# First version of a gated two-relation graph layer with residual and layer norm, written with hand-placed semaphores, software-pipelined engine loops and a byte-packed adjacency transpose

A Trainium2 kernel in raw Bass, reviewed for correctness before it was run.

## The reference

~~~python
import numpy as np
import jax
import jax.numpy as jnp
def _softmax(x, axis=-1):
    return jax.nn.softmax(x, axis=axis)
def _gelu(x):
    return jax.nn.gelu(x, approximate=True)
def _silu(x):
    return jax.nn.silu(x)
def _sigmoid(x):
    return jax.nn.sigmoid(x)
def _layernorm(x, axis=-1, eps=1e-05):
    m = jnp.mean(x, axis=axis, keepdims=True)
    v = jnp.var(x, axis=axis, keepdims=True)
    return (x - m) / jnp.sqrt(v + eps)
def _scatter_add(tgt, idx, src, axis=0):
    return tgt.at[idx].add(src)
def _segment_sum(src, seg, n):
    return jax.ops.segment_sum(src, seg, n)
kernel_name = 'mk_adj_resnorm_d1_adj_r2_a66e38'
def setup_inputs(seed: int=0):
    np.random.seed(seed)
    _w = jnp.asarray
    def _rec_inputs():
        import jax
        import jax.numpy as jnp
        _gk = jax.random.key(seed)
        x = -0.0005963 + 1.001 * jax.random.normal(jax.random.fold_in(_gk, 1), (2048, 256), jnp.float32)
        _w = (1.0 + jnp.arange(2048, dtype=jnp.float32)) ** (-0.5)
        _w = _w / _w.mean()
        _pij = jnp.clip(0.0078125 * _w[:, None] * _w[None, :], 0.0, 1.0)
        _a = jax.random.uniform(jax.random.fold_in(_gk, 2), (2048, 2048)) < _pij
        _af = _a.astype(jnp.float32)
        adj = _af
        return (x, adj)
    x, adj = _rec_inputs()
    def _L0_gnn_setup():
        import jax, jax.numpy as jnp
        import numpy as np
        N = 3072
        D_IN = 256
        D_OUT = 256
        DENSITY = 0.005
        key = jax.random.key(seed)
        ks = jax.random.split(key, 12)
        x = jax.random.normal(ks[0], (N, D_IN), dtype=jnp.float32)
        adj_a = (jax.random.uniform(ks[1], (N, N)) < DENSITY).astype(jnp.float32)
        adj_b = (jax.random.uniform(ks[2], (N, N)) < DENSITY).astype(jnp.float32)
        W_sa = jax.random.normal(ks[3], (D_IN, D_OUT), dtype=jnp.float32) * (1.414 / np.sqrt(D_IN + D_OUT))
        a_sa = jax.random.normal(ks[4], (1, 2 * D_OUT), dtype=jnp.float32) * (1.414 / np.sqrt(1 + 2 * D_OUT))
        stdv = 1.0 / np.sqrt(D_OUT)
        W_gcnb = jax.random.uniform(ks[5], (D_IN, D_OUT), minval=-stdv, maxval=stdv, dtype=jnp.float32)
        b_gcnb = jax.random.uniform(ks[6], (D_OUT,), minval=-stdv, maxval=stdv, dtype=jnp.float32)
        s = 1.0 / np.sqrt(2 * D_IN)
        Wa = jax.random.uniform(ks[7], (1, 2 * D_IN), minval=-s, maxval=s, dtype=jnp.float32)
        ba = jax.random.uniform(ks[8], (1,), minval=-s, maxval=s, dtype=jnp.float32)
        Wb = jax.random.uniform(ks[9], (1, 2 * D_IN), minval=-s, maxval=s, dtype=jnp.float32)
        bb = jax.random.uniform(ks[10], (1,), minval=-s, maxval=s, dtype=jnp.float32)
        return {'x': x, 'adj_a': adj_a, 'adj_b': adj_b, 'W_sa': W_sa, 'a_sa': a_sa, 'W_gcnb': W_gcnb, 'b_gcnb': b_gcnb, 'Wa': Wa, 'ba': ba, 'Wb': Wb, 'bb': bb}
    _L0_gnn_all = _L0_gnn_setup()
    _L0_gnn_in = {k: v for k, v in _L0_gnn_all.items() if k in ('W_sa', 'a_sa', 'W_gcnb', 'b_gcnb', 'Wa', 'ba', 'Wb', 'bb')}
    del _L0_gnn_all
    return {'x': x, 'adj': adj, 'L0_gnn_W_sa': _L0_gnn_in['W_sa'], 'L0_gnn_a_sa': _L0_gnn_in['a_sa'], 'L0_gnn_W_gcnb': _L0_gnn_in['W_gcnb'], 'L0_gnn_b_gcnb': _L0_gnn_in['b_gcnb'], 'L0_gnn_Wa': _L0_gnn_in['Wa'], 'L0_gnn_ba': _L0_gnn_in['ba'], 'L0_gnn_Wb': _L0_gnn_in['Wb'], 'L0_gnn_bb': _L0_gnn_in['bb']}
def reference(x, adj, L0_gnn_W_sa, L0_gnn_a_sa, L0_gnn_W_gcnb, L0_gnn_b_gcnb, L0_gnn_Wa, L0_gnn_ba, L0_gnn_Wb, L0_gnn_bb):
    import jax
    import jax.numpy as jnp
    def _L0_gnn_ref(x, adj_a, adj_b, W_sa, a_sa, W_gcnb, b_gcnb, Wa, ba, Wb, bb):
        import jax, jax.numpy as jnp
        import numpy as np
        N = 3072
        D_IN = 256
        D_OUT = 256
        DENSITY = 0.005
        type_sum_a = adj_a @ x
        type_sum_b = adj_b @ x
        attn_a = jax.nn.sigmoid(jnp.concatenate([type_sum_a, x], axis=1) @ Wa.T + ba)
        attn_b = jax.nn.sigmoid(jnp.concatenate([type_sum_b, x], axis=1) @ Wb.T + bb)
        h = x @ W_sa
        Hd = h.shape[1]
        s_left = h @ a_sa[0, :Hd]
        s_right = h @ a_sa[0, Hd:]
        scores = s_left[:, None] + s_right[None, :]
        e = jnp.where(adj_a != 0, jnp.exp(-jax.nn.leaky_relu(scores, 0.01)), 0.0)
        attn = e / (jnp.sum(e, axis=1, keepdims=True) + 1e-05)
        x_a = attn @ h
        x_b = adj_b @ (x @ W_gcnb) + b_gcnb
        return jax.nn.sigmoid(attn_a * x_a + attn_b * x_b)
    x = _layernorm(x + _L0_gnn_ref(x, adj, adj, L0_gnn_W_sa, L0_gnn_a_sa, L0_gnn_W_gcnb, L0_gnn_b_gcnb, L0_gnn_Wa, L0_gnn_ba, L0_gnn_Wb, L0_gnn_bb), axis=-1)
    return x
_drawn_inputs = setup_inputs
def setup_inputs(seed=0):
    import zlib
    import numpy as np
    out = dict(_drawn_inputs(seed))
    spreads = {}
    factors = {'L0_gnn_a_sa': 3.375, 'L0_gnn_b_gcnb': 8.0, 'L0_gnn_Wa': 3.152}
    for name, (base, spread) in spreads.items():
        noise = np.random.default_rng([zlib.crc32(name.encode()), seed]).standard_normal(out[name].shape)
        drawn = base * np.exp(spread * noise) if base else spread * noise
        out[name] = jnp.asarray(drawn.astype(out[name].dtype))
    for name, factor in factors.items():
        out[name] = (out[name] * factor).astype(out[name].dtype)
    return out
~~~

## The kernel

A first version; none has passed the check yet.

The kernel projects x once, folding the attention vectors and gate weights into extra matmul columns. It then takes sixteen tiles of 128 destination rows through attention sums, neighbour sums, gates, residual and layer norm. The adjacency is packed to bytes holding 1 or 2, transposed four bytes per fp32 word, and decoded to 0 or 1. The softmax numerator is factored as exp(-0.01z)·min(exp(-0.99z), 1), so only the clipped part is computed per edge. Every engine runs its own two-slot pipeline, ordered entirely by semaphores.

~~~python
import concourse.bass as bass
from concourse import mybir
from contextlib import ExitStack
def gated_two_relation_gnn_kernel(
    nc: bass.Bass,
    x: bass.AP,
    adj: bass.AP,
    W_sa: bass.AP,
    a_sa: bass.AP,
    W_g: bass.AP,
    b_g: bass.AP,
    Wa: bass.AP,
    ba: bass.AP,
    Wb: bass.AP,
    bb: bass.AP,
    out: bass.AP,
):
    fp32 = mybir.dt.float32
    f32r = mybir.dt.float32r
    u8 = mybir.dt.uint8
    ALU = mybir.AluOpType
    ACT = mybir.ActivationFunctionType
    AX = mybir.AxisListType
    P = 128
    N, D = x.shape
    NT = N // P
    NC = D // P
    PACK = 4
    NB = NT // PACK
    EW = D + 2
    MW = D + 2
    GW = D + 4
    SLOPE = 0.01
    EPS_DEN, EPS_LN = 1e-05, 1e-05
    x_v = x.rearrange("(b p q) d -> p b (q d)", b=NB, q=PACK)
    adj_v = adj.rearrange("(b p q) j -> b q p j", b=NB, q=PACK)
    out_v = out.rearrange("(b p q) d -> b q p d", b=NB, q=PACK)
    ctx = ExitStack()
    with ctx:
        def sb(name, shape, dt=fp32):
            return ctx.enter_context(nc.sbuf_tensor(name, shape, dt))
        def pb(name):
            return ctx.enter_context(nc.psum_tensor(name, [P, 512], fp32))
        def sem(name):
            return ctx.enter_context(nc.semaphore(name))
        xs = sb("xs", [P, NT, D])
        wsa = sb("wsa", [P, NC, EW])
        wg = sb("wg", [P, NC, GW])
        a_bc = sb("a_bc", [P, 2, D])
        bg_bc = sb("bg_bc", [P, D])
        gate_bias = sb("gate_bias", [P, 2])
        adj_in = sb("adj_in", [P, 2, N])
        ident = sb("ident", [P, P])
        ones = sb("ones", [P, P])
        eps = sb("eps", [P, 1])
        minus_half = sb("minus_half", [P, 1])
        x_slot = sb("x_slot", [P, 2, D])
        xT = sb("xT", [P, 2, NC, P])
        hD = sb("hD", [P, NT, EW])
        xw_hi = sb("xw_hi", [P, NT, MW], f32r)
        xw_lo = sb("xw_lo", [P, NT, MW], f32r)
        s_rl = sb("s_rl", [P, NT, 2])
        dc = sb("dc", [P, NT, 2])
        gate_own = sb("gate_own", [P, NT, 2])
        wprod = sb("wprod", [P, 2 * NC, D])
        sl_sq = sb("sl_sq", [P, 2, P])
        sl_bc = sb("sl_bc", [P, NT, P])
        mask8 = sb("mask8", [P, 2, N], u8)
        maskT = sb("maskT", [P, 2, NT, P], f32r)
        su = sb("su", [P, NT, P])
        sg = sb("sg", [P, NT, P])
        eT = sb("eT", [P, 2, NT, P])
        gz = sb("gz", [P, 2])
        gt = sb("gt", [P, 2])
        gate = sb("gate", [P, 2])
        den = sb("den", [P, 1])
        rden = sb("rden", [P, 1])
        coef = sb("coef", [P, 1])
        xb_bias = sb("xb_bias", [P, D])
        xb_gated = sb("xb_gated", [P, D])
        mix = sb("mix", [P, D])
        tmix = sb("tmix", [P, D])
        res = sb("res", [P, D])
        stats = sb("stats", [P, 6])
        mean_var = sb("mean_var", [P, 2])
        var_eps = sb("var_eps", [P, 1])
        rstd = sb("rstd", [P, 1])
        y = sb("y", [P, 2, D])
        pT = [pb("pT0"), pb("pT1")]
        pE = [pb("pE0"), pb("pE1")]
        pM = [pb("pM0"), pb("pM1")]
        pS = [pb("pS0"), pb("pS1")]
        x_in = [sem(f"x_in{b}") for b in range(NB)]
        w_in = sem("w_in")
        small_in = sem("small_in")
        adj_arrived = [sem("adj_arrived0"), sem("adj_arrived1")]
        zeros_set = sem("zeros_set")
        const = sem("const")
        wprod_done = sem("wprod_done")
        wcol_done = sem("wcol_done")
        x_slot_full = sem("x_slot_full")
        xT_made = sem("xT_made")
        xT_copied = sem("xT_copied")
        proj_done = sem("proj_done")
        dc_done = sem("dc_done")
        hi_done = sem("hi_done")
        sq_done = sem("sq_done")
        pE_read = sem("pE_read")
        pM_read = sem("pM_read")
        hD_col_done = sem("hD_col_done")
        slT_made = sem("slT_made")
        sl_bc_done = sem("sl_bc_done")
        encoded = sem("encoded")
        maskT_made = sem("maskT_made")
        decoded = sem("decoded")
        su_done = sem("su_done")
        sg_done = sem("sg_done")
        eT_done = sem("eT_done")
        sums_done = sem("sums_done")
        gz_done = sem("gz_done")
        gt_done = sem("gt_done")
        gate_done = sem("gate_done")
        den_done = sem("den_done")
        rden_done = sem("rden_done")
        coef_done = sem("coef_done")
        xb_bias_done = sem("xb_bias_done")
        xb_gated_done = sem("xb_gated_done")
        mix_done = sem("mix_done")
        tmix_done = sem("tmix_done")
        res_done = sem("res_done")
        stats_done = sem("stats_done")
        var_done = sem("var_done")
        var_eps_done = sem("var_eps_done")
        rstd_done = sem("rstd_done")
        y_done = sem("y_done")
        y_out = [sem("y_out0"), sem("y_out1")]
        block = ctx.enter_context(nc.Block())
        def steps(eng, first, last, body):
            pairs = (last - first) // 2
            if pairs > 1:
                with eng.Fori(0, pairs) as r:
                    for t in (first, first + 1):
                        body(r * 2 + t, t % 2, r + t // 2)
            else:
                for t in range(first, first + 2 * pairs):
                    body(t, t % 2, t // 2)
            if (last - first) % 2:
                body(last - 1, (last - 1) % 2, (last - 1) // 2)
        def from_tile(t, n):
            return not isinstance(t, int) or t >= n
        @block.sync
        def _(sp):
            for b in range(NB):
                sp.dma_start(xs[:, PACK * b:PACK * (b + 1), :].rearrange("p q d -> p (q d)"),
                             x_v[:, b, :]).then_inc(x_in[b], 16)
            def load(b, q):
                sp.dma_start(adj_in[:, q % 2, :], adj_v[b, q]).then_inc(adj_arrived[q % 2], 16)
            def store(b, q):
                sp.wait_ge(y_done, b * PACK + (q + 1))
                sp.dma_start(out_v[b, q], y[:, q % 2, :]).then_inc(y_out[q % 2], 16)
            load(0, 0)
            load(0, 1)
            for q in range(2, PACK):
                sp.wait_ge(encoded, q - 1)
                load(0, q)
            with sp.Fori(0, NB - 1) as b:
                for q in range(PACK):
                    sp.wait_ge(encoded, b * PACK + (q + PACK - 1))
                    load(b + 1, q)
                    store(b, q)
            for q in range(PACK):
                store(NB - 1, q)
            for slot in range(2):
                sp.wait_ge(y_out[slot], 16 * (NT // 2))
        @block.gpsimd
        def _(pool):
            nc.gpsimd.memset(ident[:], 0.0).then_inc(zeros_set, 1)
            pool.wait_ge(zeros_set, 1)
            nc.gpsimd.affine_select(out=ident[:], in_=ident[:], compare_op=ALU.not_equal, fill=1.0,
                                    base=0, pattern=[[-1, P]], channel_multiplier=1).then_inc(const, 1)
            nc.gpsimd.memset(ones[:], 1.0).then_inc(const, 1)
            nc.gpsimd.memset(eps[:], EPS_LN).then_inc(const, 1)
            nc.gpsimd.memset(minus_half[:], -0.5).then_inc(const, 1)
            nc.gpsimd.memset(hD[:, :, D + 1], 0.0).then_inc(const, 1)
            def fill_slot(k, slot, _):
                if from_tile(k, 2):
                    pool.wait_ge(xT_made, k - 1)
                nc.gpsimd.tensor_copy(x_slot[:, slot, :], xs[:, k, :]).then_inc(x_slot_full, 1)
            for b in range(NB):
                pool.wait_ge(x_in[b], 16)
                if b == 0:
                    fill_slot(0, 0, 0)
                    fill_slot(1, 1, 0)
                    steps(pool, 2, PACK, fill_slot)
                else:
                    steps(pool, PACK * b, PACK * (b + 1), fill_slot)
            def inverse_deviation(t, *_):
                pool.wait_ge(var_done, t + 1)
                nc.gpsimd.tensor_tensor(var_eps[:], mean_var[:, 1:2], eps[:], ALU.add).then_inc(var_eps_done, 1)
                pool.wait_ge(var_eps_done, t + 1)
                nc.gpsimd.tensor_tensor(rstd[:], var_eps[:], minus_half[:], ALU.pow).then_inc(rstd_done, 1)
            pool.wait_ge(const, 5)
            steps(pool, 0, NT, inverse_deviation)
        @block.scalar
        def _(act):
            act.dma_start(wsa[:, :, 0:D], W_sa.rearrange("(c p) n -> p c n", p=P)).then_inc(w_in, 16)
            act.dma_start(a_bc[:].rearrange("p s n -> p (s n)"), a_sa.to_broadcast([P, 2 * D])).then_inc(w_in, 16)
            act.dma_start(wg[:, :, 0:D], W_g.rearrange("(c p) n -> p c n", p=P)).then_inc(w_in, 16)
            with nc.allow_non_contiguous_dma(reason="columns of 128 weights"):
                for n, w in enumerate((Wa, Wb)):
                    for half in range(2):
                        col = D + 2 * half + n
                        act.dma_start(wg[:, :, col], w[0, half * D:(half + 1) * D].rearrange("(c p) -> p c", p=P)
                                      ).then_inc(w_in, 16)
            act.dma_start(bg_bc[:], b_g.rearrange("(o n) -> o n", o=1).to_broadcast([P, D])).then_inc(small_in, 16)
            act.dma_start(gate_bias[:, 0:1], ba.rearrange("(o n) -> o n", o=1).to_broadcast([P, 1])).then_inc(small_in, 16)
            act.dma_start(gate_bias[:, 1:2], bb.rearrange("(o n) -> o n", o=1).to_broadcast([P, 1])).then_inc(small_in, 16)
            def projected(k, slot, _):
                act.wait_ge(proj_done, k + 1)
                nc.scalar.activation(dc[:, k, :], pE[slot][:, D:D + 2], ACT.Exp, scale=-SLOPE).then_inc(dc_done, 1)
                nc.scalar.activation(xw_hi[:, k, :], pM[slot][:, 0:MW], ACT.Copy).then_inc(hi_done, 1)
            def keep_sl(k, slot, _):
                act.wait_ge(slT_made, k + 1)
                nc.scalar.activation(sl_bc[:, k, :], pS[slot][:, 0:P], ACT.Copy).then_inc(sl_bc_done, 1)
            def projected_and_keep(k, slot, half):
                projected(k, slot, half)
                keep_sl(k - 1, 1 - slot, half)
            projected(0, 0, 0)
            steps(act, 1, NT, projected_and_keep)
            keep_sl(NT - 1, 1, 0)
            def decode(t, slot):
                act.wait_ge(maskT_made, t + 1)
                if from_tile(t, 2):
                    act.wait_ge(sums_done, t - 1)
                nc.scalar.activation(
                    maskT[:, slot].rearrange("p (b q) i -> p b q i", q=PACK),
                    pT[slot][:, :].bitcast(u8).rearrange("p (b i q) -> p b q i", b=NB, q=PACK),
                    ACT.Copy, bias=-1.0).then_inc(decoded, 1)
            def exponentials(t):
                act.wait_ge(su_done, t + 1)
                if from_tile(t, 1):
                    act.wait_ge(eT_done, t)
                nc.scalar.activation(sg[:].rearrange("p k i -> p (k i)"), su[:].rearrange("p k i -> p (k i)"),
                                     ACT.Exp, scale=SLOPE - 1.0).then_inc(sg_done, 1)
            def gates(t):
                act.wait_ge(gz_done, t + 1)
                nc.scalar.activation(gt[:], gz[:], ACT.Tanh, scale=0.5).then_inc(gt_done, 1)
            def squash(t):
                act.wait_ge(mix_done, t + 1)
                nc.scalar.activation(tmix[:], mix[:], ACT.Tanh, scale=0.5).then_inc(tmix_done, 1)
            decode(0, 0)
            exponentials(0)
            decode(1, 1)
            exponentials(1)
            def beside_sums(t, slot, _):
                decode(t + 1, 1 - slot)
                gates(t - 1)
                exponentials(t + 1)
                squash(t - 1)
            steps(act, 1, NT - 1, beside_sums)
            for t in (NT - 2, NT - 1):
                gates(t)
                squash(t)
        @block.vector
        def _(dve):
            dve.wait_ge(w_in, 16 * 7)
            n = 0
            for c in range(NC):
                for side, col in ((1, D), (0, D + 1)):
                    nc.vector.tensor_tensor(wprod[:, n, :], wsa[:, c, 0:D], a_bc[:, side, :], ALU.mult).then_inc(wprod_done, 1)
                    n += 1
                    dve.wait_ge(wprod_done, n)
                    nc.vector.reduce_sum(wsa[:, c, col:col + 1], wprod[:, n - 1, :], axis=AX.X).then_inc(wcol_done, 1)
            def copy_xT(k, slot):
                dve.wait_ge(xT_made, k + 1)
                if from_tile(k, 2):
                    dve.wait_ge(proj_done, k - 1)
                nc.vector.tensor_copy(xT[:, slot].rearrange("p c i -> p (c i)"), pT[slot][:, 0:D]).then_inc(xT_copied, 1)
            def projected(k, slot):
                dve.wait_ge(dc_done, k + 1)
                if from_tile(k, 2):
                    dve.wait_ge(slT_made, k - 1)
                nc.vector.tensor_scalar(sl_sq[:, slot, :], ones[:], pE[slot][:, D + 1:D + 2], None,
                                        ALU.mult).then_inc(sq_done, 1)
                nc.vector.tensor_scalar(hD[:, k, 0:D], pE[slot][:, 0:D], dc[:, k, 0:1], None, ALU.mult)
                nc.vector.tensor_copy(s_rl[:, k, :], pE[slot][:, D:D + 2]).then_inc(pE_read, 1)
                dve.wait_ge(hi_done, k + 1)
                nc.vector.tensor_tensor(xw_lo[:, k, :], pM[slot][:, 0:MW], xw_hi[:, k, :].bitcast(fp32), ALU.subtract)
                nc.vector.tensor_tensor(gate_own[:, k, :], pM[slot][:, MW:GW], gate_bias[:], ALU.add).then_inc(pM_read, 1)
            def copy_and_projected(k, slot, _):
                copy_xT(k + 1, 1 - slot)
                projected(k, slot)
            def encode(t, slot, half):
                dve.wait_ge(adj_arrived[slot], half * 16 + 16)
                if from_tile(t, 2):
                    dve.wait_ge(maskT_made, t - 1)
                nc.vector.tensor_scalar(mask8[:, slot, :], adj_in[:, slot, :], 0.0, 1.0,
                                        ALU.not_equal, ALU.add).then_inc(encoded, 1)
            dve.wait_ge(const, 5)
            dve.wait_ge(small_in, 48)
            copy_xT(0, 0)
            copy_and_projected(0, 0, 0)
            copy_and_projected(1, 1, 0)
            steps(dve, 2, NT // 2, copy_and_projected)
            encode(0, 0, 0)
            steps(dve, NT // 2, NT - 1, copy_and_projected)
            encode(1, 1, 0)
            projected(NT - 1, 1)
            nc.vector.tensor_copy(hD[:, :, D], dc[:, :, 0]).then_inc(hD_col_done, 1)
            dve.wait_ge(pE_read, NT)
            dve.wait_ge(pM_read, NT)
            dve.wait_ge(sl_bc_done, NT)
            def add_s(t):
                if from_tile(t, 1):
                    dve.wait_ge(sg_done, t)
                nc.vector.tensor_tensor(su[:], sl_bc[:, t, :].unsqueeze(1).to_broadcast([P, NT, P]),
                                        s_rl[:, :, 0].unsqueeze(2).to_broadcast([P, NT, P]), ALU.add).then_inc(su_done, 1)
            def weigh(t, slot):
                dve.wait_ge(sg_done, t + 1)
                dve.wait_ge(decoded, t + 1)
                if from_tile(t, 2):
                    dve.wait_ge(sums_done, t - 1)
                flat = "p k i -> p (k i)"
                nc.vector.scalar_tensor_tensor(eT[:, slot].rearrange(flat), sg[:].rearrange(flat), 1.0,
                                               maskT[:, slot].bitcast(fp32).rearrange(flat),
                                               ALU.min, ALU.mult).then_inc(eT_done, 1)
            def gate_logits(t, slot):
                dve.wait_ge(sums_done, t + 1)
                nc.vector.tensor_tensor(gz[:], pM[slot][:, D:D + 2], gate_own[:, t, :], ALU.add).then_inc(gz_done, 1)
                nc.vector.tensor_scalar(den[:], pE[slot][:, D:D + 1], dc[:, t, 1:2], EPS_DEN,
                                        ALU.mult, ALU.add).then_inc(den_done, 1)
                dve.wait_ge(den_done, t + 1)
                nc.vector.reciprocal(rden[:], den[:]).then_inc(rden_done, 1)
            def mix_sums(t, slot):
                dve.wait_ge(gt_done, t + 1)
                nc.vector.tensor_scalar(gate[:], gt[:], 0.5, 0.5, ALU.mult, ALU.add).then_inc(gate_done, 1)
                dve.wait_ge(gate_done, t + 1)
                dve.wait_ge(rden_done, t + 1)
                nc.vector.tensor_scalar(coef[:], gate[:, 0:1], dc[:, t, 1:2], rden[:, 0:1],
                                        ALU.mult, ALU.mult).then_inc(coef_done, 1)
                nc.vector.tensor_scalar(xb_bias[:], bg_bc[:], gate[:, 1:2], None, ALU.mult).then_inc(xb_bias_done, 1)
                dve.wait_ge(xb_bias_done, t + 1)
                nc.vector.scalar_tensor_tensor(xb_gated[:], pM[slot][:, 0:D], gate[:, 1:2], xb_bias[:],
                                               ALU.mult, ALU.add).then_inc(xb_gated_done, 1)
                dve.wait_ge(coef_done, t + 1)
                dve.wait_ge(xb_gated_done, t + 1)
                nc.vector.scalar_tensor_tensor(mix[:], pE[slot][:, 0:D], coef[:, 0:1], xb_gated[:],
                                               ALU.mult, ALU.add).then_inc(mix_done, 1)
            def residual(t):
                dve.wait_ge(tmix_done, t + 1)
                nc.vector.scalar_tensor_tensor(res[:], tmix[:], 0.5, xs[:, t, :], ALU.mult, ALU.add).then_inc(res_done, 1)
                dve.wait_ge(res_done, t + 1)
                nc.vector.bn_stats(stats[:], res[:]).then_inc(stats_done, 1)
            def variance(t):
                nc.vector.bn_aggr(mean_var[:], stats[:]).then_inc(var_done, 1)
            def normalise(t, slot, half):
                dve.wait_ge(rstd_done, t + 1)
                if from_tile(t, 2):
                    dve.wait_ge(y_out[slot], half * 16)
                nc.vector.tensor_scalar(y[:, slot, :], res[:], mean_var[:, 0:1], rstd[:, 0:1],
                                        ALU.subtract, ALU.mult).then_inc(y_done, 1)
            add_s(0)
            weigh(0, 0)
            add_s(1)
            encode(2, 0, 1)
            weigh(1, 1)
            def beside_sums(t, slot, half):
                add_s(t + 1)
                if from_tile(t, 2):
                    normalise(t - 2, slot, half - 1)
                gate_logits(t - 1, 1 - slot)
                mix_sums(t - 1, 1 - slot)
                if not isinstance(t, int) or t + 2 < NT:
                    encode(t + 2, slot, half + 1)
                residual(t - 1)
                dve.wait_ge(stats_done, t)
                weigh(t + 1, 1 - slot)
                variance(t - 1)
            for t in (1, 2, 3):
                beside_sums(t, t % 2, t // 2)
            steps(dve, 4, NT - 2, beside_sums)
            beside_sums(NT - 2, 0, NT // 2 - 1)
            normalise(NT - 3, 1, NT // 2 - 2)
            for t in (NT - 2, NT - 1):
                gate_logits(t, t % 2)
                mix_sums(t, t % 2)
                residual(t)
                dve.wait_ge(stats_done, t + 1)
                variance(t)
                normalise(t, t % 2, t // 2)
        @block.tensor
        def _(pe):
            def transpose_x(k, slot):
                pe.wait_ge(x_slot_full, k + 1)
                if from_tile(k, 2):
                    pe.wait_ge(xT_copied, k - 1)
                for c in range(NC):
                    last = nc.tensor.transpose(pT[slot][:, c * P:(c + 1) * P], x_slot[:, slot, c * P:(c + 1) * P], ident[:])
                last.then_inc(xT_made, 1)
            def project(k, slot):
                pe.wait_ge(xT_copied, k + 1)
                if from_tile(k, 2):
                    pe.wait_ge(pE_read, k - 1)
                    pe.wait_ge(pM_read, k - 1)
                for c in range(NC):
                    nc.tensor.matmul(pE[slot][:, 0:EW], xT[:, slot, c, :], wsa[:, c, :], start=c == 0, stop=c == NC - 1)
                for c in range(NC):
                    last = nc.tensor.matmul(pM[slot][:, 0:GW], xT[:, slot, c, :], wg[:, c, :],
                                            start=c == 0, stop=c == NC - 1)
                last.then_inc(proj_done, 1)
            def transpose_sl(k, slot):
                pe.wait_ge(sq_done, k + 1)
                if from_tile(k, 2):
                    pe.wait_ge(sl_bc_done, k - 1)
                nc.tensor.transpose(pS[slot][:, 0:P], sl_sq[:, slot, :], ident[:]).then_inc(slT_made, 1)
            def all_three(k, slot, _):
                transpose_x(k + 1, 1 - slot)
                project(k, slot)
                transpose_sl(k - 1, 1 - slot)
            pe.wait_ge(const, 5)
            transpose_x(0, 0)
            transpose_x(1, 1)
            pe.wait_ge(w_in, 16 * 7)
            pe.wait_ge(wcol_done, 2 * NC)
            project(0, 0)
            all_three(1, 1, 0)
            all_three(2, 0, 1)
            steps(pe, 3, NT - 1, all_three)
            project(NT - 1, 1)
            transpose_sl(NT - 2, 0)
            transpose_sl(NT - 1, 1)
            def transpose_mask(t, slot):
                pe.wait_ge(encoded, t + 1)
                if from_tile(t, 2):
                    pe.wait_ge(decoded, t - 1)
                words = mask8[:, slot, :].bitcast(fp32)
                for b in range(NB):
                    last = nc.tensor.transpose(pT[slot][:, b * P:(b + 1) * P], words[:, b * P:(b + 1) * P], ident[:])
                last.then_inc(maskT_made, 1)
            def sums(t, slot):
                pe.wait_ge(decoded, t + 1)
                pe.wait_ge(eT_done, t + 1)
                if from_tile(t, 2):
                    pe.wait_ge(mix_done, t - 1)
                for k in range(NT):
                    ends = dict(start=k == 0, stop=k == NT - 1)
                    nc.tensor.matmul(pE[slot][:, 0:EW], eT[:, slot, k, :], hD[:, k, :], **ends)
                    nc.tensor.matmul(pM[slot][:, 0:MW], maskT[:, slot, k, :], xw_hi[:, k, :], start=k == 0, stop=False)
                    last = nc.tensor.matmul(pM[slot][:, 0:MW], maskT[:, slot, k, :], xw_lo[:, k, :],
                                            start=False, stop=k == NT - 1)
                last.then_inc(sums_done, 1)
            pe.wait_ge(xT_copied, NT)
            transpose_mask(0, 0)
            transpose_mask(1, 1)
            pe.wait_ge(hD_col_done, 1)
            pe.wait_ge(hi_done, NT)
            pe.wait_ge(pM_read, NT)
            sums(0, 0)
            def transposes_and_sums(t, slot, _):
                transpose_mask(t + 1, 1 - slot)
                sums(t, slot)
            steps(pe, 1, NT - 1, transposes_and_sums)
            sums(NT - 1, 1)
_INS = ['x', 'adj', 'L0_gnn_W_sa', 'L0_gnn_a_sa', 'L0_gnn_W_gcnb', 'L0_gnn_b_gcnb', 'L0_gnn_Wa', 'L0_gnn_ba',
        'L0_gnn_Wb', 'L0_gnn_bb']
_OUT_SHAPE, _OUT_DTYPE = (2048, 256), 'float32'
def kernel(**inputs):
    import numpy as _np
    import concourse.bacc as _bacc
    from concourse import mybir as _mybir
    from concourse.bass_utils import run_bass_kernel_spmd as _run
    nc = _bacc.Bacc("TRN2", target_bir_lowering=False, num_devices=1)
    arrays, args = {}, []
    for name in _INS:
        a = _np.ascontiguousarray(inputs[name])
        arrays[f"in_{name}_dram"] = a
        args.append(nc.dram_tensor(f"in_{name}_dram", a.shape, _mybir.dt.from_np(a.dtype), kind="ExternalInput").ap())
    args.append(nc.dram_tensor("out_dram", _OUT_SHAPE, _mybir.dt.from_np(_np.dtype(_OUT_DTYPE)),
                               kind="ExternalOutput").ap())
    gated_two_relation_gnn_kernel(nc, *args)
    r = _run(nc, [arrays], core_ids=[0])
    return r.results[0]["out_dram"]
~~~

## The check

The check is the build for the chip, then a run in the instruction-level simulator with its race detector on. The run must end, and the outputs must be finite and agree with the reference within bounds. The ways it can end:

A. it passes
B. a data race: two accesses to the same memory (SBUF, PSUM or DRAM) that nothing orders, a PSUM bank conflict among them
C. a semaphore race: a wait that different increments can meet, or an increment or clear that is not ordered with a wait and can change what the wait sees
D. deadlock or hang: instructions wait on each other for ever, whether the build finds the cycle, the simulator stops, or the run times out
E. NaN or inf turns up in an output or on the way
F. wrong values: finite, but they differ from the reference by more than the check allows
G. a read of memory that was never written or still holds another tile's data, or an access out of bounds
H. the build refuses the kernel: no space, an operand or instruction that the hardware rules do not allow, or a check of the builder such as low-precision accumulation
I. the chip stops the program with an error

## The review, before the run

**Layouts.** Tile t = 4b+q holds rows 512b+4p+q, in both `x_v` and `adj_v`. Word 128b+p of a mask row holds columns 512b+4p+0..3. After the word transpose, partition p therefore carries node tile (b,q), which is what the `"p (b i q) -> p b q i"` read delivers. Bytes of 1 or 2 give fp32 exponent fields of 2 or 4, so no word is subnormal or NaN. Reading u8 from PSUM is legal, since the Trainium skill's PSUM page restricts only narrow writes.

**Projection phase.** `transpose_x` waits `xT_copied >= k-1`, `copy_xT` waits `proj_done >= k-1`, and `project` waits `pE_read` and `pM_read >= k-1`. Each matches a two-slot reuse. DVE touches pE only after `dc_done` and pM only after `hi_done`, so ACT and DVE never read one bank together. `w_in` is 7×16 = 112, `small_in` is 48, `const` is 5 and `wcol_done` is 4. All of these waits ask for the total.

**Phase change.** The mask transposes into pT wait `xT_copied >= 16`. `sums(0)` waits `hD_col_done`, `hi_done` and `pM_read`. The hD and pE accesses precede the `hD_col_done` copy in DVE order.

**Main loop, slot reuse.**
- maskT: `decode(t)` waits `sums_done >= t-1`. That sum itself waited for `eT_done`, so the reader in `weigh` is covered.
- eT: `weigh` waits `sums_done >= t-1`.
- pE and pM: `sums` waits `mix_done >= t-1`, and mix is the last PSUM reader.
- su and sg alternate through `sg_done` and `eT_done`.
- mask8 waits `maskT_made >= t-1`.

**Same-engine hazards.** The Vector engine page says program order does not protect a read after a write. wprod, den, gate, xb_bias, coef, res and stats all have explicit waits. mean_var is covered through `rstd_done`. The overwrite of res after `normalise(t-2)` is ordered through mix, ACT and `tmix_done`.

**Loads and stores.** Load T waits `encoded >= T-1`. In the loop this is 4b+q+3 for T = 4b+4+q, so one load per slot semaphore is in flight. `encode(6, 0, 3)` waits 64, which is four loads. `normalise(12, 0, 6)` waits 96, which is six stores. SP finally waits 128 on each `y_out`.

**Deadlock.** In beside_sums(t), DVE needs sums(t-1), gates(t-1) and decode(t+1). decode(t+1) needs encode(t+1), which ran in the previous trip. Load t+2 sits behind store(t-3), whose `normalise` also ran in the previous trip. The peeled ends meet: ACT ends its loop with decode(15), PE ends with sums(15), and DVE finishes tiles 13, 14 and 15 by hand.

**Loop peeling.** Register tiles make `from_tile` true. The smallest such case is sums(1), which waits `mix_done >= 0` and is harmless.

**Space and initialisation.** About 165 KiB per partition is used, with exactly eight PSUM banks and under 60 semaphores. wsa columns D and D+1, wg columns D to D+3, and hD columns D and D+1 are all written before use.

**Numerics.** s_left and s_right each have spread near 3.4, so |z| stays near 25 and `sg` does not overflow. The mask is exact in float32r, and the hi/lo split restores precision in xw. Replacing the sigmoid by 0.5·tanh drops a constant that layer norm removes. An empty row gives 1e5 × 0, which is finite.

**Least trusted.** The decode, `ACT.Copy, bias=-1.0` on a bitcast PSUM view, would leave masks of 1 and 2 if Copy ignored its bias. Next come builder questions: register-indexed pointer scalars such as `dc[:, t, 1:2]`, a PSUM pointer scalar for `sl_sq`, `ALU.pow` in a GpSimd `tensor_tensor`, and float32r operands 258 wide. Nothing in the code shows any of them failing. The Vector engine page's account of scalars reads a [P, 1] operand per partition, and the PSUM page counts pointer scalars outside its one-input limit.

Chances: A 0.60, B 0.07, C 0.03, D 0.05, E 0.02, F 0.07, G 0.03, H 0.12, I 0.01.

Forecast: A

## The result

The version passed the check.

## Why

No earlier try and no run with a part left out is shown. The pass gives the outcome; the reasons below are read from the code, and every slip described is not run.

**Main-loop order between DVE and ACT.** In one trip the DVE code order is `add_s(t + 1)`, `normalise(t - 2, ...)`, `gate_logits(t - 1, ...)`, `mix_sums(t - 1, ...)`, `encode`, `residual(t - 1)`, `weigh(t + 1, ...)`, `variance(t - 1)`. The ACT order is `decode(t + 1, ...)`, `gates(t - 1)`, `exponentials(t + 1)`, `squash(t - 1)`. Each ACT step finds its DVE producer earlier in the DVE list or in an older trip, and the reverse holds too.

A slip would be `weigh(t + 1)` placed before `gate_logits(t - 1)`. `weigh` would wait for `sg_done` from `exponentials(t + 1)`, which stands behind `gates(t - 1)`. `gates` would wait for `gz_done`, which stands behind `weigh`. Neither could move.

**PSUM banks.** In the projection both ACT and DVE read pE and pM. DVE waits `dc_done` before pE and `hi_done` before pM, so ACT has finished with the bank. `pE_read` and `pM_read` then carry both readers' completion to PE. In the main loop `pe.wait_ge(mix_done, t - 1)` releases pE and pM, because the `mix` instruction is the last reader of pE and waits `xb_gated_done`, which the last reader of pM raises. Waiting on `gz_done` there instead would not cover the reads in `mix_sums`; the order would then rest on the `eT_done` wait, since `weigh(t)` follows `mix_sums(t - 2)` and `residual(t - 2)` in the DVE order.

**Single-copy buffers.** `res` and `mean_var` have one copy each. `normalise(t - 2)` stands before `mix_sums(t - 1)`, and `residual(t - 1)` and `variance(t - 1)` come after the wait on `tmix_done`, which is ordered through mix and ACT, so tile t-2 is finished before its values are replaced. Swapped, the row would be normalised from the next tile's data. Pool's read of `mean_var` is over too, since `normalise` waited `rstd_done`.

**DMA counts.** Load T waits `encoded` of T-1, so tile T-2 has left `adj_in`. Load T-2 had arrived before that encode, so each `adj_arrived` semaphore has one load in flight. `half * 16 + 16` therefore names exactly one load. The stores use the same pattern with `y_out[slot]`. The shared `w_in` and `small_in` are waited for only at their totals of 112 and 48.

**xs.** DVE reads `xs` in `residual` without any wait on `x_in`. The order is transitive. Pool waits `x_in[b]` and fills `x_slot`, PE raises `xT_made`, and DVE waits for that in `copy_xT` for all sixteen tiles.

**Mask bytes.** `ALU.not_equal, ALU.add` stores 1 or 2, so every packed word is a normal fp32 number. `ACT.Copy, bias=-1.0` restores 0 or 1, which float32r holds exactly. With bytes 0 or 1, some words would be subnormal; what the transpose does with those is not shown. Had the bias been ignored, every absent edge would count as one, and the outputs should have differed plainly.

**Formula.** For z of either sign, exp(-leaky(z)) equals exp(-0.01z)·min(exp(-0.99z), 1). The first factor splits into `dc` per node, and EPS is added after the own-node factor, as in the reference. The 0.5 left out of the sigmoid shifts a whole row, which layer norm removes.

**Not settled.** The error margin, the need for the `xw_lo` half, and how the race detector treats reuse within one in-order engine cannot be read from a bare pass.

## On a chip

The pass leaves open the precision of float32r products, GpSimd `ALU.pow` and the `Exp` and `Tanh` results on silicon. The Trainium skill's ScalarE page reports measured `exp` errors up to 165 ULP on inputs in [1,2) and a table target of 4 for `tanh`; for float32r products and `ALU.pow` nothing shown decides.

## The review in hindsight

The forecast was right. The deciding step was the slot-by-slot matching of waits, in particular "`sums` waits `mix_done >= t-1`, and mix is the last PSUM reader" and "Load T waits `encoded >= T-1`". Those settled the reuse of pE, pM and `adj_in` with numbers.

At least two closures are missing. The deadlock paragraph lists sums(t-1), gates(t-1) and decode(t+1), but DVE also needs `squash(t - 1)` and `exponentials(t + 1)`, and the first stands behind the second on ACT. The line `act.wait_ge(su_done, t + 1)`, met by the `add_s` at the head of the trip, and `act.wait_ge(eT_done, t)`, met by the previous trip's `weigh`, close it. The review also never says what orders DVE's read of `xs`, which follows through Pool and PE.

The 0.12 for a build refusal rested on operand forms the review could not confirm; the pass shows the builder and simulator took them.

## What to carry to other kernels

In a hand-synchronised pipeline, write each engine's steps for one trip in code order and check that the lists of all engines can be merged into one order in which every wait is met by an earlier step of that trip or of an older one. For every single-copy buffer, find the last reader on each engine and check that each is ordered before the next write. When a DMA semaphore is reused, check that only one transfer per semaphore is in flight or that the wait asks for the total: the Trainium skill's DMA page explains that two transfers in flight can together fill a count early. Trace inputs that an engine reads without waiting for their load back through the engines that did wait.
